# A change to a kernel

A Trainium2 kernel in raw Bass. Each change is traced through the code before it is run; then its result is given, and at the end why.

## The inputs

The reference program's inputs, by name, type and shape:

~~~text
x: float32 [8, 128, 128]
ctx_1024: float32 [8, 120, 128]
L0_attn_Wqkv: float32 [384, 128]
L0_attn_Wg: float32 [16, 128]
L0_attn_bg: float32 [16]
L0_attn_Wb: float32 [16, 128]
L0_attn_bb: float32 [16]
L0_attn_Wout: float32 [128, 128]
L0_xattn_Wq: float32 [128, 128]
L0_xattn_bq: float32 [128]
L0_xattn_Wk: float32 [128, 128]
L0_xattn_bk: float32 [128]
L0_xattn_Wv: float32 [128, 128]
L0_xattn_bv: float32 [128]
L0_xattn_Wo: float32 [128, 128]
L0_xattn_bo: float32 [128]
L0_ffn_W1: float32 [128, 512]
L0_ffn_b1: float32 [512]
L0_ffn_quantum_phases: float32 [512]
L0_ffn_quantum_weights_real: float32 [512]
L0_ffn_quantum_weights_imag: float32 [512]
L0_ffn_W2: float32 [512, 128]
L0_ffn_b2: float32 [128]
L1_attn_W_in: float32 [128, 512]
L1_attn_b_in: float32 [512]
L1_attn_W_x: float32 [256, 32]
L1_attn_b_x: float32 [32]
L1_attn_W_dt: float32 [256, 256]
L1_attn_b_dt: float32 [256]
L1_attn_W_out: float32 [256, 128]
L1_attn_b_out: float32 [128]
L1_attn_A_log: float32 [256, 16]
L1_attn_D_param: float32 [256]
L1_xattn_gamma_media: float32 [128]
L1_xattn_beta_media: float32 [128]
L1_xattn_gamma_lat: float32 [128]
L1_xattn_beta_lat: float32 [128]
L1_xattn_Wq: float32 [128, 1024]
L1_xattn_bq: float32 [1024]
L1_xattn_Wkv: float32 [128, 2048]
L1_xattn_bkv: float32 [2048]
L1_xattn_Wo: float32 [1024, 128]
L1_xattn_bo: float32 [128]
L1_ffn_W_r: float32 [128, 128]
L1_ffn_W_k: float32 [128, 128]
L1_ffn_W_v: float32 [128, 128]
L1_ffn_mu_r: float32 [128]
L1_ffn_mu_k: float32 [128]
~~~

## The kernel

This version passes the check below. Parts that the changes do not touch are left out, as marked.

~~~python
from contextlib import ExitStack
import numpy as np
import concourse.bass as bass
from concourse import mybir
F32 = mybir.dt.float32
BF16 = mybir.dt.bfloat16
ALU = mybir.AluOpType
ACT = mybir.ActivationFunctionType
AX = mybir.AxisListType
P = 128
B, T, D = 8, 128, 128
BT = B * T
# ... lines 13 to 64 left out
def decoder(nc, first, x, early, context, fold, late, rows, out):
    with ExitStack() as ctx:
        sems = {}
        def S(name):
            name = RIDES[name][0] if name in RIDES else name
            if name not in sems:
                sems[name] = ctx.enter_context(nc.semaphore(name))
            return sems[name]
# ... lines 73 to 116 left out
        ps = ctx.enter_context(nc.psum_tensor("ps", [P, 8 * BANK], F32))
# ... lines 118 to 134 left out
        def bank(k, n=1):
            return ps[:, k * BANK:(k + n) * BANK]
# ... lines 137 to 308 left out
        def _(ve):
# ... lines 310 to 462 left out
            then(nc.vector.tensor_reduce(parts[:, 1], prod_a[:, 0:C, ring].rearrange("p j c t i -> p (c t) i j"), AX.X, ALU.add))
            tt(osb.rearrange("p (i t) -> p t i", i=DH)[:, first * C:], parts[:, 0], parts[:, 1], ALU.add).then_inc(S("osb_last"), 1)
            def key_rows(n):
                ve.wait_ge(S("key0_mm"), n + 1)
                stt(key0[:, n * HB:(n + 1) * HB],
                    bank(n)[:, 0:HB * TC].rearrange("p (b t) -> p b t", b=HB)[:, :, 0:NK], W("bk0"),
                    W("mask_k").unsqueeze(1).to_broadcast([P, HB, NK]), ALU.add, ALU.mult).then_inc(S("key0"), 1)
            def value_rows(n):
                ve.wait_ge(S("val0_mm"), n + 1)
                tt(val0[0:NK, n * HB:(n + 1) * HB], bank(6 + n)[0:NK].rearrange("p (b c) -> p b c", b=HB),
                   W("mask_v")[0:NK].unsqueeze(1).to_broadcast([NK, HB, D]), ALU.mult).then_inc(S("val0"), 1)
            def half(g):
                return range(g * HB, (g + 1) * HB)
            def normal(n, g, k):
                norm_finish(n, g, half(g), landing(g, k), xrow[:, n % 2])
            ve.wait_ge(S("o_rows_mm"), DH)
            nc.vector.tensor_copy(ot[:, 0:512].rearrange("p (n i) -> p n i", i=DH),
                                  bank(6, 2).rearrange("p (i n) -> p n i", i=DH)[:, 0:P // 2]).then_inc(S("o_rows"), 1)
            ve.wait_ge(S("o_cols_mm"), HB)
            nc.vector.tensor_copy(otT[:, 0:512], bank(4)).then_inc(S("o_cols"), 1)
            landed(1, 0, 2)
            key_rows(0)
            normal(1, 0, 2)
            key_rows(1)
            landed(1, 1, 3)
            value_rows(0)
            value_rows(1)
            def by_head(ap, g):
                return ap[:, g * HB:(g + 1) * HB].unsqueeze(2).to_broadcast([P, HB, NM, H])
            s2m, s2d, s2r = (ap.rearrange("p (b h) -> p b h", h=H) for ap in (s2_max, s2_den, s2_rden))
            s2e, s2p = (ap.rearrange("p (b m h) -> p b m h", b=B, h=H) for ap in (s2_e, s2_p))
            def shifted(g):
                h = slice(g * HB, (g + 1) * HB)
                ve.wait_ge(S("score0"), (g + 1) * HB)
                sc = bank(2 + g).rearrange("p (b n) -> p b n", b=HB)[:, :, 0:NK]
                then(nc.vector.tensor_reduce(s2m[:, h], sc.rearrange("p b (m h) -> p b h m", h=H), AX.X, ALU.max))
                tt(s2e[:, h], sc.rearrange("p b (m h) -> p b m h", h=H), by_head(s2m, g),
                   ALU.subtract).then_inc(S("score0_shift"), 1)
            def probabilities(g):
                h = slice(g * HB, (g + 1) * HB)
                ve.wait_ge(S("exp0"), g + 1)
# ... lines 504 to 511 stand in the diff
            landed(2, 0, 2)
            normal(2, 0, 2)
            landed(2, 1, 3)
            normal(2, 1, 3)
            def fraction(k):
                ve.wait_ge(S("angle"), 2 * (k + 1))
                if k >= 2:
                    ve.wait_ge(S("fraction"), k - 1)
                whole, turns = s3_t[:, k % 2], s3_ang[:, k]
                then(ts(whole, turns, ROUND, None, ALU.add))
                stt(turns, whole, ROUND, turns, ALU.subtract, ALU.subtract).then_inc(S("fraction"), 1)
            def gate3(k):
                ve.wait_ge(S("sine"), k + 1)
                for m in range(2):
                    f = 2 * (k % 2) + m
                    ang = s3_ang[:, k, m * 512:(m + 1) * 512]
                    stt(ang, ang, s3_cf[:, f:f + 1], bank(s3_banks[k] + m), ALU.mult, ALU.add).then_inc(S("gated"), 1)
            def rectified(k):
                for m in range(2):
                    f = 2 * (k % 2) + m
                    ts(s3_act[1][:, f], s3_ang[:, k, m * 512:(m + 1) * 512], W("b1")[:, f:f + 1], 0.0,
                       ALU.add, ALU.max).then_inc(S("act3_second"), 1)
            def last_fraction(m):
                ve.wait_ge(S("angle"), 7 + m)
                ve.wait_ge(S("fraction"), 2 + m)
                at = slice(m * 512, (m + 1) * 512)
                whole, turns = s3_t[:, 1, at], s3_ang[:, 3, at]
                then(ts(whole, turns, ROUND, None, ALU.add))
                stt(turns, whole, ROUND, turns, ALU.subtract, ALU.subtract).then_inc(S("fraction"), 1)
            fraction(0)
            fraction(1)
            gate3(0)
            gate3(1)
            fraction(2)
            last_fraction(0)
            landed(3, 0, 0)
            last_fraction(1)
            normal(3, 0, 0)
            gate3(2)
            gate3(3)
            ve.wait_ge(S("gated"), 2 * NF)
# ... lines 553 to 564 left out
            stt(dtu[:, 0, h0], dtu[:, 0, h0], 1.0, bank(4), ALU.subtract, ALU.subtract).then_inc(S("dt_lost"), 1)
# ... lines 566 to 569 left out
            ve.wait_ge(S("dt_lost"), 1)
# ... lines 571 to 578 left out
                ve.wait_ge(S("b_mm"), q + 1)
                if s == 0 and q:
                    ve.wait_ge(S("dtu_ready"), q // NS)
                tt(chain(q), dtu[:, n, cols(g)], chain(q), ALU.mult).then_inc(S("drive"), 1)
            def scan_of(q):
                ve.wait_ge(S("fade"), q + 1)
                ve.wait_ge(S("drive"), q + 1)
                if q >= NBUF:
                    ve.wait_ge(S("read_out"), q - NBUF + 1)
                nc.vector.tensor_tensor_scan(hist[:, q % NBUF], fade[:, q % NFADE], chain(q), 0.0,
                                             ALU.mult, ALU.add).then_inc(S("scan"), 1)
            def gate_turned(m):
                ve.wait_ge(*after("y_back", m + 1))
                ve.wait_ge(S("gz"), m + 1)
                at = cols(m // 2)
                tt(yg[:, m % 2, at], y_back(m), gz[:, m % 2, at], ALU.mult).then_inc(S("y_gated"), 1)
            def variances(g):
                h = slice(g * HB, (g + 1) * HB)
                statistics(range(g * HB, (g + 1) * HB), sbuf_rows(0))
                latent_variance(g)
                ts(veps[:, h], mv[:, h, 1], EPS, None, ALU.add).then_inc(S("var"), 1)
            def normal4(g):
                norm_finish(4, g, range(g * HB, (g + 1) * HB), sbuf_rows(0), xrow[:, 0])
            def latents(g):
                ve.wait_ge(S("lat_rstd"), g + 1)
                for b in range(g * HB, (g + 1) * HB):
                    ts(kv_lat[:, b], xrow[:, 0, b], mv[:, b, 0:1], lat_rstd[:, b:b + 1], ALU.subtract, ALU.mult).then_inc(S("normed"), 1)
            def shift(u):
                sim = sim_bank(u)[:, 0:512].rearrange("p (h n) -> p h n", h=2)[:, :, 0:KV]
                ve.wait_ge(S("sim"), u + 1)
                nc.vector.tensor_reduce(s5_max[:, u % 2], sim, AX.X, ALU.max, negate=True).then_inc(S("sim_max"), 1)
            def inverse5(u):
                ve.wait_ge(S("exp5"), 2 * (u + 1))
                return nc.vector.reciprocal(s5_rden[:, u % 2], s5_den[:, u % 2])
            def normal5(u):
                then(inverse5(u))
                pr = s5_p[:, u % 2]
                tt(pr, pr, s5_rden[:, u % 2].unsqueeze(2).to_broadcast([P, 2, KV]), ALU.mult).then_inc(S("prob5"), 1)
            drive_of(0)
            for q in range(NQ):
                if q + 1 < NQ:
                    drive_of(q + 1)
# ... lines 621 to 627 stand in the diff
                if q == 21:
                    ve.wait_ge(*after("bc_mid", 1))
                    b_low(1)
                if q == 31:
                    gate_turned(0)
                if q == NK4 + 3:
                    gate_turned(1)
                if q == NK4 + 5:
                    landed(4, 0, 4)
                if q == NK4 + 20:
                    gate_turned(2)
                for u, (q_max, q_sum) in enumerate(((12, 14), (16, 18), (19, 21), (22, 24), (25, 27), (27, 29), (29, NS * 2))):
                    if q == NK4 + q_sum:
                        inverse5(u).then_inc(S("inverse5"), 1)
                    if q == NK4 + q_max:
                        shift(u)
            last = NQ - 1
            ve.wait_ge(S("scan"), NQ)
            ve.wait_ge(*c_ready(last))
            ve.wait_ge(S("seen_used"), last - NBUF + 1)
            tt(seen[:, last % NBUF], hist[:, last % NBUF], c_wide[:, last % NBUF], ALU.mult).then_inc(S("read_last"), 1)
            def add5(b):
                ve.wait_ge(S("y5_part"), 4 * (b + 1))
                if b % HB == 0:
                    ve.wait_ge(S("residual"), 7 + b // HB)
                tt(xrow[:, 1, b], out5_bank(b), xres[:, b], ALU.add).then_inc(S("y5_out"), 1)
            def stat5(b):
                ve.wait_ge(S("y5_out"), b + 1)
                then(nc.vector.bn_stats(stats[:, b], xrow[:, 1, b]))
                then(nc.vector.bn_aggr(mv[:, b], stats[:, b]))
                for first, last in PARTS:
                    if b == last - 1:
                        ts(veps[:, first:last], mv[:, first:last, 1], EPS, None, ALU.add).then_inc(S("var"), 1)
            def finish5(part):
                norm_finish(5, part, range(*PARTS[part]), sbuf_rows(1), xrow[:, 1])
            def gated_residual(part):
                first, last = PARTS[part]
                h = slice(first * T, last * T)
                ve.wait_ge(S("recept"), part + 1)
                ve.wait_ge(S("kv_mm"), last)
                then(stt(gate6[:, h], gate6[:, h], 1.0, bank(key6[part])[:, 0:(last - first) * T], ALU.add, ALU.mult))
                then(stt(xrow[:, 0, first:last], gate6[:, h].rearrange("p (b c) -> p b c", c=D), 0.5,
# ... lines 670 to 713 left out
        def _(po):
# ... lines 715 to 848 left out
            def softplus(m, part):
                if part == 0:
                    po.wait_ge(S("dt_exp"), m + 1)
                    step(ts(kept_of(m), exp_of(m), 1.0, 1.0, ALU.mult, ALU.add))
                if part == 1:
                    join()
                    step(ts(kept_of(m), kept_of(m), 1.0, -1.0, ALU.mult, ALU.add))
                if part == 2:
                    join()
                    step(tt(kept_of(m), exp_of(m), kept_of(m), ALU.subtract))
                if part == 3:
                    join()
                    po.wait_ge(S("dt_relu"), m + 1)
                    step(tt(dt_of(m), dt_of(m), kept_of(m), ALU.add))
                if part == 4:
                    join()
                    po.wait_ge(S("dt_log"), m + 1)
                    tt(dt_of(m), dt_of(m), dt_l[:, m - 1], ALU.add).then_inc(S("dt"), 1)
                if part == 5:
                    po.wait_ge(S("dt"), m + 1)
                    tt(kept_of(m), dt_of(m), u4[:, m % 2, cols(m // 2)], ALU.mult).then_inc(S("dtu_ready"), 1)
            SOFTPLUS = {1: (1, 4, 5, 6, 10, 11), 2: (17, 18, 19, 20, 26, 28), 3: (24, 30, 32, 34, 36, 41)}
            def latent_scale(g):
                h = slice(g * HB, (g + 1) * HB)
                po.wait_ge(S("var"), halves(4, g))
                return tt(lat_rstd[:, h], lat_rstd[:, h], mhalf[:, h], ALU.pow)
            def scaled_latents(g, part):
                h = slice(g * HB, (g + 1) * HB)
                if part == 0:
                    po.wait_ge(S("turned"), 3 * B + HB * (g + 1))
                    step(tt(kv_lat[:, h], kv_lat[:, h], row_in[:, ROWS.index("g_lat")].unsqueeze(1).to_broadcast([P, HB, D]), ALU.mult))
                else:
                    join()
                    tt(kv_lat[:, h], kv_lat[:, h], row_in[:, ROWS.index("be_lat")].unsqueeze(1).to_broadcast([P, HB, D]),
                       ALU.add).then_inc(S("kv_lat"), 1)
            for q in range(NQ - 1):
                po.wait_ge(S("scan"), q + 1)
                po.wait_ge(*c_ready(q))
                if q >= NBUF:
                    po.wait_ge(S("seen_used"), q - NBUF + 1)
                tt(seen[:, q % NBUF], hist[:, q % NBUF], c_wide[:, q % NBUF], ALU.mult).then_inc(S("read_out"), 1)
# ... lines 890 to 896 stand in the diff
                    tt(fold_bo[:], fold_bo[:], row_in[:, ROWS.index("bo1")], ALU.add).then_inc(S("fold_bo"), 1)
                if q == NK4 + 5:
                    step(latent_scale(0))
                    then(ts(mean_rstd[:, 0:HB], mv[:, 0:HB, 0], -1.0, None, ALU.mult))
                    tt(lat_mean[:], mean_rstd[:, 0:HB], lat_rstd[:, 0:HB], ALU.mult).then_inc(S("lat_rstd"), 1)
                    power(4, 0)
                    po.wait_ge(S("rstd"), halves(4, 0))
                    tt(mean_rstd[:, 0:HB], mean_rstd[:, 0:HB], rstd[:, 0:HB], ALU.mult).then_inc(S("mean_rstd"), 1)
                if q == NK4 + 13:
                    scaled_latents(0, 0)
                if q == NK4 + 16:
                    scaled_latents(0, 1)
                if q == NK4 + 22:
                    po.wait_ge(S("fold_bo"), 1)
                    residual_half(5, 0, fold_bo[:])
                if q == NK4 + 25:
                    residual(4, 1, row_in[:, ROWS.index("b_out")])
            latent_scale(1).then_inc(S("lat_rstd"), 1)
            power(4, 1)
            scaled_latents(1, 0)
            scaled_latents(1, 1)
            residual_half(5, 1, fold_bo[:])
            ts(omm[:, 0:1], W("mu_k"), -1.0, 1.0, ALU.mult, ALU.add).then_inc(S("one_minus_mu"), 1)
            ts(omm[:, 1:2], W("mu_r"), -1.0, 1.0, ALU.mult, ALU.add).then_inc(S("one_minus_mu"), 1)
            po.wait_ge(S("one_minus_mu"), 2)
            for n, (w, mu) in enumerate((("w_k", "mu_k"), ("w_r", "mu_r"))):
                ts(w_now[:, n], W(w), W(mu), None, ALU.mult).then_inc(S("w_mixed"), 1)
                ts(w_prev[:, n], W(w), omm[:, n:n + 1], None, ALU.mult).then_inc(S("w_mixed"), 1)
            po.wait_ge(S("seen_used"), NQ)
            nc.gpsimd.memset(xpad[:, :, 0:1], 0.0).then_inc(S("xpad"), 1)
            for n, part in ORDER[ORDER.index((5, 0)):]:
                first, last = PARTS[part]
                po.wait_ge(S("var"), halves(n, part))
                tt(rstd[:, first:last], veps[:, first:last], mhalf[:, first:last], ALU.pow).then_inc(S("rstd"), 1)
        @block.scalar
        def _(ac):
            act = nc.scalar.activation
            tables = [0]
            def table_of(function):
                if tables[0]:
                    ac.wait_ge(S("table"), tables[0])
                act(table[:], ident[:, 0:1], function, bias=float(function == ACT.Ln)).then_inc(S("table"), 1)
                tables[0] += 1
            def columns_out(n, g):
                ac.wait_ge(S("turned"), (n - 1) * B + HB * (g + 1))
                act(xcol[:, g * HB:(g + 1) * HB], turned_bank(n, g).rearrange("p (b t) -> p b t", b=HB),
                    ACT.Copy).then_inc(S("xcol"), 1)
# ... lines 944 to 995 left out
                ac.wait_ge(S("o_mm"), NR * (g + 1) - g * NTAIL)
                act(osb.rearrange("p (i t) -> p i t", i=DH)[:, :, g * NR * C:g * NR * C + n],
                    bank(6 + g)[:, 0:n * DH].rearrange("p (t i) -> p i t", i=DH), ACT.Copy).then_inc(S("osb"), 1)
            for c in range(NC - 1):
                if c == NC - 2:
                    outputs_out(0)
                if c == 1:
                    ac.wait_ge(*after("u_first", 2))
                if c == NC - NP - 1:
                    ac.wait_ge(S("solved_last"), 1)
                    act(w_lent, X[:, lent, :, DH:], ACT.Copy).then_inc(S("w_ps"), 1)
                if c:
                    if c >= 3:
                        ac.wait_ge(S("u_ready"), 2 * (c - 2))
                    act(u_terms[:, c % 2, :, :, DH], X[:, c, :, 0:DH].rearrange("p t i -> p i t"), ACT.Copy).then_inc(S("u0_laid"), 1)
                    ac.wait_ge(S("state_ready"), 2 * c)
                else:
                    ac.wait_ge(S("state_zero"), 1)
                act(s_terms[:, c % 2, :, :, C], state[:, c], ACT.Copy, scale=gcum[:, c, C - 1:C]).then_inc(S("s_laid"), 1)
                if c < C:
                    raw_scores(c)
            ac.wait_ge(S("u_ready"), 2 * (NC - 3))
            act(u_terms[:, (NC - 1) % 2, :, :, DH], X[:, NC - 1, :, 0:DH].rearrange("p t i -> p i t"), ACT.Copy).then_inc(S("u0_laid"), 1)
            table_of(ACT.Exp)
            outputs_out(1)
            ac.wait_ge(S("o_rows"), 1)
            act(ot[:, 512:].rearrange("p (n i) -> p n i", i=DH),
                bank(6, 2).rearrange("p (i n) -> p n i", i=DH)[:, P // 2:], ACT.Copy).then_inc(S("o_rows_second"), 1)
            ac.wait_ge(S("o_cols_mm"), 2 * HB)
            act(otT[:, 512:], bank(5), ACT.Copy).then_inc(S("o_cols_second"), 1)
            def queries0(g):
                ac.wait_ge(S("q0_mm"), g + 1)
                act(s2_q[:, g * 512:(g + 1) * 512], bank(g), ACT.Identity, bias=W("bq0")).then_inc(S("q0"), 1)
            def exponentials0(g):
                e = s2_e[:, g * HB * NK:(g + 1) * HB * NK]
                ac.wait_ge(S("score0_shift"), g + 1)
                act(e, e, ACT.Exp, scale=float(DH) ** -0.5).then_inc(S("exp0"), 1)
            def turned0(g):
                ac.wait_ge(S("probT0_mm"), HB * (g + 1))
                act(s2_pT[0:NK, g * 512:(g + 1) * 512], bank(4 + g)[0:NK], ACT.Copy).then_inc(S("probT0"), 1)
            def mixed0(g):
                ac.wait_ge(S("o0_mm"), HB * (g + 1))
# ... lines 1038 to 1045 stand in the diff
            na = neg_a.rearrange("p n s -> p (n s)")
            act(na, W("a_log"), ACT.Exp).then_inc(S("neg_a"), 1)
            ac.wait_ge(S("neg_a"), 1)
            act(na, na, ACT.Copy, scale=-1.0).then_inc(S("neg_a"), 1)
            mixed0(0)
            ac.wait_ge(S("theta"), 1)
            table_of(ACT.Silu)
            act(s3_sin, s3_th, ACT.Sin).then_inc(S("theta_sin"), 1)
            turned0(1)
            mixed0(1)
            def angle(k, blocks=(0, 1)):
                for m in blocks:
                    f = 2 * (k % 2) + m
                    ac.wait_ge(S("hid_mm"), 2 * k + m + 1)
                    act(s3_ang[:, k, m * 512:(m + 1) * 512], bank(s3_banks[k] + m), ACT.Identity,
                        bias=s3_bias[:, f:f + 1], scale=0.1 / TWO_PI).then_inc(S("angle"), 1)
            def rectified(k):
                for m in range(2):
                    f = 2 * (k % 2) + m
                    ac.wait_ge(S("gated"), 2 * k + m + 1)
                    act(s3_act[0][:, f], s3_ang[:, k, m * 512:(m + 1) * 512], ACT.Relu,
                        bias=W("b1")[:, f:f + 1]).then_inc(S("act3"), 1)
            def sine(k):
                ac.wait_ge(S("fraction"), k + 1)
                act(s3_ang[:, k], s3_ang[:, k], ACT.Sin, scale=-2 * PI_F).then_inc(S("sine"), 1)
            columns_out(2, 0)
            angle(0)
            angle(1)
            columns_out(2, 1)
            sine(0)
            angle(2, (0,))
            sine(1)
            angle(2, (1,))
            rectified(0)
            rectified(1)
            angle(3)
            sine(2)
            for m in range(2):
                ac.wait_ge(S("fraction"), 4 + m)
                ins = act(s3_ang[:, 3, m * 512:(m + 1) * 512], s3_ang[:, 3, m * 512:(m + 1) * 512], ACT.Sin, scale=-2 * PI_F)
            ins.then_inc(S("sine"), 1)
            for m in range(2):
                ac.wait_ge(S("turned"), 2 * B + 2 * (m + 1))
                act(xcol[:, 2 * m:2 * m + 2], bank(4 - 3 * m)[:, 0:2 * T].rearrange("p (b t) -> p b t", b=2),
                    ACT.Copy).then_inc(S("xcol"), 1)
            def inner(n, g, k):
                ac.wait_ge(S("u_mm"), NH * g + n + 1)
                act(u4[:, n, cols(g)], bank(k), ACT.Silu, bias=W("b_in")[:, n:n + 1]).then_inc(S("u_in"), 1)
            def gate_in(n, g, k):
                ac.wait_ge(S("z_mm"), NH * g + n + 1)
                act(gz[:, n, cols(g)], bank(k), ACT.Silu, bias=W("b_in")[:, NH + n:NH + n + 1]).then_inc(S("gz"), 1)
            def rows_b(g, k):
                ac.wait_ge(S("xdbl_mm"), g + 1)
                act(bc_f[0:32, cols(g)], bank(k)[0:32], ACT.Identity, bias=W("b_x")[0:32]).then_inc(S("xdbl"), 1)
                act(bc_parts[0:32, cols(g)], bank(k)[0:32], ACT.Identity, bias=W("b_x")[0:32]).then_inc(S("bc_high"), 1)
            def step_abs(m, k, dst):
                ac.wait_ge(S("dt_mm"), m + 1)
                act(dst, bank(k), ACT.Abs, bias=W("b_dt")[:, m % 2:m % 2 + 1]).then_inc(S("dt_abs"), 1)
            def step_relu(m, k, dst):
                ac.wait_ge(S("dt_mm"), m + 1)
                act(dst, bank(k), ACT.Relu, bias=W("b_dt")[:, m % 2:m % 2 + 1]).then_inc(S("dt_relu"), 1)
            def step_exp(m, dst):
                ac.wait_ge(S("dt_abs"), m + 1)
                act(dst, dst, ACT.Exp, scale=-1.0).then_inc(S("dt_exp"), 1)
            def step_log(m, dst, src):
                ac.wait_ge(S("dt_exp"), m + 1)
                act(dst, src, ACT.Ln, bias=1.0).then_inc(S("dt_log"), 1)
            def block_of(tile, m):
                return tile[:, m % 2, cols(m // 2)]
            def fading(q):
                g, n, s = at_step(q)
                if s == 0:
                    ac.wait_ge(S("dt"), q // NS + 1)
                if q >= NFADE:
                    ac.wait_ge(S("scan"), q - NFADE + 1)
                act(fade[:, q % NFADE].rearrange("p (b t) -> p b t", t=T)[:, :, 1:],
                    dt[:, n, cols(g)].rearrange("p (b t) -> p b t", t=T)[:, :, 1:], ACT.Exp,
                    scale=neg_a[:, n, s:s + 1]).then_inc(S("fade"), 1)
            for n in range(NH):
                inner(n, 0, 4 + n)
# ... lines 1126 to 1135 stand in the diff
            ac.wait_ge(S("neg_a"), 2)
            fading(0)
            fading(1)
            fading(2)
            def latents_out(g):
                ac.wait_ge(S("turned"), 3 * B + HB * (g + 1))
                act(kvT[:, g * HB:(g + 1) * HB, TC:], bank(6 + g).rearrange("p (b t) -> p b t", b=HB), ACT.Identity,
                    bias=W("be_lat"), scale=W("g_lat")).then_inc(S("kvT_lat"), 1)
            def query_out(g, h):
                ac.wait_ge(S("q5_mm"), g * XH + h + 1)
                act(s5_q[g][h], query_bank(g, h), ACT.Identity,
                    bias=fold_bq[:, h:h + 1], scale=float(D) ** -0.5).then_inc(S("q5"), 1)
            def exponentials(u):
                ac.wait_ge(S("sim_max"), u + 1)
                if u >= 2:
                    ac.wait_ge(S("probT5_mm"), u - 1)
                for h in range(2):
                    act(s5_p[:, u % 2, h], sim_bank(u)[:, h * 256:h * 256 + KV], ACT.Exp, bias=s5_max[:, u % 2, h:h + 1],
                        accum_out=s5_den[:, u % 2, h:h + 1]).then_inc(S("exp5"), 1)
            def turned_out(u):
                ac.wait_ge(S("probT5_mm"), u + 1)
                if u >= 2:
                    ac.wait_ge(S("z5_mm"), u - 1)
                act(s5_pT[:, u % 2], turned5_bank(u), ACT.Copy).then_inc(S("probT5"), 1)
            def mixed_out(u):
                ac.wait_ge(S("z5_mm"), u + 1)
                if u >= 4:
                    ac.wait_ge(S("y5_part"), u - 3)
                act(s5_z[:, u % 4], mixed5_bank(u), ACT.Copy).then_inc(S("z5"), 1)
            def y_out(m):
                ac.wait_ge(S("seen_used"), (m + 1) * NS)
                act(yg[:, m % 2, cols(m // 2)], y_bank(m), ACT.Copy).then_inc(S("y0_out"), 1)
            def scaled5(u):
                ac.wait_ge(*after("inverse5", u + 1))
                for h in range(2):
                    ins = act(s5_p[:, u % 2, h], s5_p[:, u % 2, h], ACT.Copy, scale=s5_rden[:, u % 2, h:h + 1])
                ins.then_inc(S("prob5"), 1)
            def ahead(q):
                return min(2 * q + 3, q + 5) if q < 25 else max(29, q + 3)
            faded = 3
            for q in range(NQ):
                if q == 0:
                    step_abs(1, 6, block_of(dt_e, 1))
                    step_relu(1, 6, block_of(dt, 1))
# ... lines 1180 to 1185 left out
                if q == 5:
                    columns_out(3, 1)
# ... lines 1188 to 1192 left out
                if q == 15:
                    step_abs(2, 6, block_of(dt_e, 2))
                    step_relu(2, 6, block_of(dt, 2))
# ... lines 1196 to 1202 left out
                if q == 20:
                    step_abs(3, 4, block_of(dt_e, 3))
                    step_relu(3, 4, block_of(dt, 3))
# ... lines 1206 to 1301 left out
        def _(pe):
            mm, turn = nc.tensor.matmul, nc.tensor.transpose
            xT = W("xT").rearrange("p (b t) -> p b t", b=B)
            def stay_awake(n, k):
                for _ in range(n):
                    mm(bank(k)[:, 0:256], ident, W("w_qkvgb")[:, 0:256], start=True, stop=True)
# ... lines 1308 to 1339 left out
            for h in range(XH):
                mm(bank(6, 2)[:, h * D:(h + 1) * D], fq[:, h], fk[:, h], start=True, stop=True).then_inc(S("fold_qk_mm"), 1)
            pe.wait_ge(S("gates"), 2)
            pe.wait_ge(S("fold_qk"), 2)
            cells = NC * C * (C - 1) // 2
            gram_j = gram_q.rearrange("p (n j) -> p n j", j=DH)
            for k, (at, end) in enumerate(((0, cells), (cells, cells + NC * C))):
                pe.wait_ge(S("gram_q"), C - 1 + k)
                for j in range(DH):
                    ins = mm(bank(6 + k)[:, 0:end - at], ident, gram_j[:, at:end, j], start=(j == 0), stop=(j == DH - 1))
                ins.then_inc(S("att_mm"), 1)
            def residual_in(n, g, k):
                if n == 1:
                    pe.wait_ge(S("x_in"), 16)
                else:
                    pe.wait_ge(S("residual"), 2 * (n - 2) + g + 1)
                mm(bank(k), ident, xres[:, g * HB:(g + 1) * HB], start=True, stop=False)
            pe.wait_ge(S("att_raw"), C)
            pe.wait_ge(*after("u_first", 2))
            for c in range(0, NC - NTAIL, 4):
                if c == 5 * C:
                    pe.wait_ge(S("u_ready"), 2 * (NC - NP - 1))
                    residual_in(1, 0, 2)
                    residual_in(1, 1, 3)
                elif c < 7 * C:
                    stay_awake(10 if c == 6 * C else 2, 5)
                n_c = min(4, NC - NTAIL - c)
                at = c % NR * C * DH
                for n, (pr, terms) in enumerate(((prod_s, DH), (prod_a, C))):
                    pe.wait_ge(S("prods"), 2 * (c + n_c - 1) + n + 1)
                    for j in range(terms):
                        ins = mm(bank(6 + c // NR)[:, at:at + n_c * C * DH], ident,
                                 pr[:, j, c % NR:c % NR + n_c].rearrange("p c t i -> p (c t i)"),
                                 start=(n == 0 and j == 0), stop=(n == 1 and j == terms - 1))
                ins.then_inc(S("o_mm"), n_c)
            pe.wait_ge(S("fold_qk"), 2)
            pe.wait_ge(S("early_in"), 16)
            pe.wait_ge(S("u_ready"), 2 * (NC - 1))
            cT = W("ctxT").rearrange("p (b t) -> p b t", b=B)
            def key0_of(g):
                mm(bank(g)[:, 0:HB * TC], W("wk0"), W("ctxT")[:, g * HB * TC:(g + 1) * HB * TC],
                   start=True, stop=True).then_inc(S("key0_mm"), 1)
# ... lines 1382 to 1388 stand in the diff
            def turn_outputs(g):
                for b in range(g * HB, (g + 1) * HB):
                    turn(bank(4, 2)[:, b * T:(b + 1) * T], ot[:, b * D:(b + 1) * D], ident).then_inc(S("o_cols_mm"), 1)
            def project1(g):
                for b in range(g * HB, (g + 1) * HB):
                    mm(bank(2, 2)[:, b * D:(b + 1) * D], otT[:, b * T:(b + 1) * T], W("w_out0"),
                       start=False, stop=b % HB == HB - 1).then_inc(S("projected"), 1)
            pe.wait_ge(S("o_rows"), 1)
            turn_outputs(0)
            pe.wait_ge(S("o_rows_second"), 1)
            turn_outputs(1)
            pe.wait_ge(S("o_cols"), 1)
            project1(0)
            pe.wait_ge(S("o_cols_second"), 1)
            project1(1)
            for g in range(2):
                for b in range(g * HB, (g + 1) * HB):
                    ins = mm(bank(6, 2)[0:NK, b * D:(b + 1) * D], cT[:, b, 0:NK], W("wv0"), start=True, stop=True)
                ins.then_inc(S("val0_mm"), 1)
            def query0(g):
                pe.wait_ge(S("xcol"), g + 1)
                mm(bank(g), W("wq0"), xcol[:, g * HB:(g + 1) * HB], start=True, stop=True).then_inc(S("q0_mm"), 1)
            def scores0(g):
                pe.wait_ge(S("q0"), g + 1)
                for b in range(g * HB, (g + 1) * HB):
                    mm(bank(2, 2)[:, b * T:b * T + NK], s2_q[:, b * T:(b + 1) * T], key0[:, b],
                       start=True, stop=True).then_inc(S("score0"), 1)
            def turn_probabilities0(g):
                pe.wait_ge(S("prob0"), g + 1)
                for b in range(g * HB, (g + 1) * HB):
                    turn(bank(4, 2)[0:NK, b * T:(b + 1) * T], s2_p[:, b * NK:(b + 1) * NK], ident).then_inc(S("probT0_mm"), 1)
            def mix0(g):
                pe.wait_ge(S("probT0"), g + 1)
                pe.wait_ge(S("val0"), g + 1)
                for b in range(g * HB, (g + 1) * HB):
                    mm(bank(0, 2)[:, b * T:(b + 1) * T], val0[0:NK, b], s2_pT[0:NK, b * T:(b + 1) * T],
                       start=True, stop=True).then_inc(S("o0_mm"), 1)
            def project2(g):
                pe.wait_ge(S("o0"), g + 1)
                for b in range(g * HB, (g + 1) * HB):
                    mm(bank(2, 2)[:, b * D:(b + 1) * D], s2_oT[:, b * T:(b + 1) * T], W("wo0"),
                       start=False, stop=b % HB == HB - 1).then_inc(S("projected"), 1)
            turn_half(1, 0)
            pe.wait_ge(S("key0"), 1)
            stay_awake(2, 0)
            query0(0)
            pe.wait_ge(S("key0"), 2)
            stay_awake(2, 1)
            scores0(0)
            turn_half(1, 1)
            stay_awake(2, 1)
            query0(1)
            stay_awake(2, 0)
            scores0(1)
            turn_probabilities0(0)
            pe.wait_ge(S("score0_shift"), 1)
            residual_in(2, 0, 2)
            mix0(0)
            stay_awake(1, 6)
            project2(0)
            turn_probabilities0(1)
            residual_in(2, 1, 3)
            mix0(1)
            stay_awake(1, 6)
            project2(1)
            w2 = W("w2").rearrange("p (f c) -> p f c", f=NF)
            def hidden(k, blocks=(0, 1)):
                g = k // 2
                pe.wait_ge(S("xcol"), 2 + g + 1)
                for m in blocks:
                    f = 2 * (k % 2) + m
                    mm(bank(s3_banks[k] + m), W("w1")[:, f * P:(f + 1) * P], xcol[:, g * HB:(g + 1) * HB],
                       start=True, stop=True).then_inc(S("hid_mm"), 1)
            def project3(g, k):
                for first in (0, 2):
                    pe.wait_ge(*((S("act3"), first + 2) if g == 0 else after("act3_second", first + 2)))
                    for b in range(g * HB, (g + 1) * HB):
                        for f in (first, first + 1):
                            ins = mm(bank(k)[:, b % HB * D:(b % HB + 1) * D], s3_act[g][:, f, b % HB * T:(b % HB + 1) * T], w2[:, f],
                                     start=False, stop=(f == NF - 1 and b == (g + 1) * HB - 1))
                        if first:
                            ins.then_inc(S("projected"), 1)
            turn_half(2, 0)
            stay_awake(2, 1)
# ... lines 1473 to 1485 stand in the diff
            for b in range(HB):
                pe.wait_ge(S("normed"), normed(3, b + 1))
                turn(bank(4 - b // 2 * 3)[:, b % 2 * T:(b % 2 + 1) * T], xrow[:, 1, b], ident).then_inc(S("turned"), 1)
            for m in range(2):
                pe.wait_ge(S("xcol"), 5 + m)
                for n in range(NH):
                    ins = mm(bank(4 + n)[:, 2 * m * T:2 * (m + 1) * T], W("w_in")[:, n * P:(n + 1) * P], xcol[:, 2 * m:2 * m + 2],
                             start=True, stop=True)
                    if m:
                        ins.then_inc(S("u_mm"), 1)
            wx = W("w_x").rearrange("p (n s) -> p n s", n=NH)
            wdt = W("w_dt").rearrange("p (n d) -> p n d", n=NH)
            def narrow(g, k, n):
                return mm(bank(k)[0:32], wx[:, n], u4[:, n, cols(g)], start=(n == 0), stop=(n == NH - 1))
            def steps(m, k, n):
                return mm(bank(k), wdt[:, n, m % 2 * P:(m % 2 + 1) * P], u4[:, n, cols(m // 2)], start=(n == 0), stop=(n == NH - 1))
            pe.wait_ge(S("gated"), 6)
            for n in range(NH):
                pe.wait_ge(S("u_in"), n + 1)
                ins = steps(0, 0, n)
            ins.then_inc(S("dt_mm"), 1)
            pe.wait_ge(S("gated"), 2 * NF)
            for n in range(NH):
                ins = narrow(0, 2, n)
            ins.then_inc(S("xdbl_mm"), 1)
            residual_in(3, 1, 7)
            project3(1, 7)
            def widen_b(q):
                g, n, s = at_step(q)
                if q == 2:
                    pe.wait_ge(S("dt"), 1)
                if q >= 3:
                    pe.wait_ge(S("scan"), q - 2)
                if q == NK4:
                    pe.wait_ge(S("bc_parts"), 2)
                mm(chain(q), pick[:, s], bc_parts[0:96, cols(g)], start=True, stop=True).then_inc(S("b_mm"), 1)
            def skip_term(n, g):
                for b in range(HB):
                    mm(y_bank(n)[:, b * T:(b + 1) * T], u4[:, n, (g * HB + b) * T:(g * HB + b + 1) * T], diag_d[:, n],
                       start=(b == 0), stop=False)
            def accumulate(p):
# ... lines 1527 to 1610 left out
                    pe.wait_ge(S("normed"), normed(5, b + 1))
                    turn(bank(turned6[part])[:, (b - first) * T:(b - first + 1) * T], xrow[:, 1, b], ident).then_inc(S("turned"), 1)
            def keys6(part):
                first, last = PARTS[part]
                pe.wait_ge(*after("w_mixed", 4))
                pe.wait_ge(S("xpad"), part + 2)
                k6 = bank(key6[part])[:, 0:(last - first) * T]
                mm(k6, w_now[:, 0], xpad[:, first:last, 1:], start=True, stop=False)
                mm(k6, w_prev[:, 0], xpad[:, first:last, 0:T], start=False, stop=True).then_inc(S("k6_mm"), 1)
            def gates6(part, batches):
                first = PARTS[part][0]
                for b in batches:
                    r6 = bank(turned6[part])[:, (b - first) * D:(b - first + 1) * D]
                    mm(r6, xpad[:, b, 1:], w_now[:, 1], start=True, stop=False)
                    mm(r6, xpad[:, b, 0:T], w_prev[:, 1], start=False, stop=True).then_inc(S("r6_mm"), 1)
            def out6(part):
                first, last = PARTS[part]
                pe.wait_ge(S("k_act"), part + 1)
                for b in range(first, last):
                    mm(bank(key6[part])[:, (b - first) * D:(b - first + 1) * D], kact[:, b * T:(b + 1) * T], W("w_v"),
                       start=True, stop=True).then_inc(S("kv_mm"), 1)
            pe.wait_ge(S("bc_parts"), 1)
            pe.wait_ge(S("pick"), 1)
            pe.wait_ge(S("xdbl"), 1)
            widen_b(0)
            widen_b(1)
            for n in range(NH):
                ins = steps(1, 6, n)
            ins.then_inc(S("dt_mm"), 1)
            stay_awake(4, 3)
            pe.wait_ge(S("diag_d"), NH)
            for q in range(NQ):
                if q + 2 < NQ:
                    widen_b(q + 2)
                if q >= 2:
                    p = q - 2
                    if p % NS == 0:
                        skip_term(p // NS % NH, p // NK4)
                    accumulate(p)
                if q in (1, 2):
                    for h in range(4 * (q - 1), 4 * q):
                        mm(bank(4, 2)[:, h * D:(h + 1) * D], fold_v[:, h], fold_o[:, h], start=True, stop=True).then_inc(S("fold_vo_mm"), 1)
# ... lines 1653 to 1658 stand in the diff
                if q in (6, 7):
                    project4(q - 6, 1, q - 2, "u_mm")
                if q == 12:
                    pe.wait_ge(S("u_in"), 2 * NH)
                    pe.wait_ge(S("dt_relu"), 2)
                if q in (12, 13):
                    ins = steps(2, 6, q - 12)
                    if q == 13:
                        ins.then_inc(S("dt_mm"), 1)
                if q in (14, 15):
                    ins = narrow(1, 7, q - 14)
                    if q == 15:
                        ins.then_inc(S("xdbl_mm"), 1)
                if q in (17, 18):
                    ins = steps(3, 4, q - 17)
                    if q == 18:
                        ins.then_inc(S("dt_mm"), 1)
                if q == 20:
                    pe.wait_ge(S("dt_relu"), 3)
                    project4(NH, 0, 6, "z_mm")
                if q == 21:
                    pe.wait_ge(S("bc_high"), 2)
                    project4(NH + 1, 0, 7, "z_mm")
                if q == 22:
                    pe.wait_ge(S("y0_out"), 1)
                    project4(NH, 1, 0, "z_mm")
                if q == 23:
                    pe.wait_ge(S("dt_relu"), 4)
                    project4(NH + 1, 1, 4, "z_mm")
                if q == 28:
                    pe.wait_ge(S("gz"), 4)
                    pe.wait_ge(S("ctx_norm"), B)
                if q in (28, 29):
                    k = q - 28
                    for i in range(HB):
                        turn(bank(CTX_BANKS[k])[:, i * T:i * T + TC], kv_ctx[0:TC, k * HB + i],
                             ident[0:TC, 0:TC]).then_inc(S("ctxT5_mm"), 1)
                if q in (31, 32):
                    k = q - 31
                    pe.wait_ge(S("kvT_ctx"), k + 1)
                    for i in range(HB):
                        turn(bank(CTX_BANKS[k])[0:TC, i * D:(i + 1) * D], kvT[:, k * HB + i, 0:TC],
# ... lines 1701 to 1716 left out
                if NK4 + 5 <= q < NK4 + 7:
                    stay_awake(2, 6)
# ... lines 1719 to 1840 left out
~~~

## The check

Each version is built for the chip and then run in the instruction-level simulator with its race detector on. The run must end, and the outputs must be finite and agree with the reference within bounds. A version can fail by a data race, a semaphore race, a deadlock, NaN or inf, wrong values, a read of memory that it has not written, or a refusal by the build. The simulator fills memory that was never written with NaN and refuses most reads of bytes that still belong to an earlier tile.

## Change 1, to the kernel above

~~~diff
--- before.py
+++ after.py
@@ -504,8 +504,8 @@
                 then(nc.vector.tensor_reduce(s2d[:, h], s2e[:, h].rearrange("p b m h -> p b h m"), AX.X, ALU.add))
                 then(nc.vector.reciprocal(s2r[:, h], s2d[:, h]))
                 tt(s2p[:, h], s2e[:, h], by_head(s2r, g), ALU.mult).then_inc(S("prob0"), 1)
+            normal(1, 1, 3)
             shifted(0)
-            normal(1, 1, 3)
             probabilities(0)
             shifted(1)
             probabilities(1)
@@ -621,7 +621,7 @@
                 scan_of(q)
                 if q == 0:
                     landed(3, 1, 7)
-                if q == 3:
+                if q == 2:
                     normal(3, 1, 7)
                 if q == 18:
                     b_left(1).then_inc(S("bc_left"), 1)
@@ -890,7 +890,7 @@
                 for m in SOFTPLUS:
                     if q in SOFTPLUS[m]:
                         softplus(m, SOFTPLUS[m].index(q))
-                if q == 2:
+                if q == 0:
                     power(3, 1)
                 if q == NK4 + 9:
                     po.wait_ge(S("fold_bo_sum"), 1)
@@ -1038,8 +1038,8 @@
                 act(s2_oT[:, g * 512:(g + 1) * 512], bank(g), ACT.Identity, bias=W("bv0")).then_inc(S("o0"), 1)
             columns_out(1, 0)
             queries0(0)
+            columns_out(1, 1)
             exponentials0(0)
-            columns_out(1, 1)
             queries0(1)
             turned0(0)
             exponentials0(1)
@@ -1126,10 +1126,9 @@
             table_of(ACT.Exp)
             step_abs(0, 0, bank(4))
             step_exp(0, bank(4))
+            step_relu(0, 0, bank(0))
             rows_b(0, 2)
-            step_relu(0, 0, bank(0))
             table_of(ACT.Ln)
-            ac.wait_ge(S("dt_lost"), 1)
             step_log(0, bank(5), bank(4))
             table_of(ACT.Exp)
             ac.wait_ge(S("fade_zero"), 1)
@@ -1382,7 +1381,6 @@
             key0_of(0)
             key0_of(1)
             pe.wait_ge(S("osb"), 2)
-            stay_awake(3, 5)
             pe.wait_ge(S("osb_last"), 1)
             for i in range(DH):
                 turn(bank(6, 2)[:, i * P:(i + 1) * P], osb[:, i * T:(i + 1) * T], ident).then_inc(S("o_rows_mm"), 1)
@@ -1473,13 +1471,12 @@
             hidden(0)
             hidden(1)
             turn_half(2, 1)
-            stay_awake(3, 6)
             hidden(2)
             hidden(3)
             pe.wait_ge(S("gated"), 1)
             residual_in(3, 0, 0)
             project3(0, 0)
-            stay_awake(8, 1)
+            stay_awake(7, 1)
             def project4(n, g, k, sem):
                 mm(bank(k), W("w_in")[:, n * P:(n + 1) * P], xcol[:, g * HB:(g + 1) * HB],
                    start=True, stop=True).then_inc(S(sem), 1)
@@ -1653,6 +1650,8 @@
                 if q == 4:
                     pe.wait_ge(S("dt_relu"), 2)
                     turn_half(3, 1)
+                if q in (4, 5):
+                    stay_awake(2, 7)
                 if q == 6:
                     pe.wait_ge(S("xcol"), 7)
                     pe.wait_ge(S("fold_vo"), 2)
~~~

### Trace

1. The hunks in order:
 - Vector: `normal(1, 1, 3)` moves ahead of `shifted(0)` (bank 3, `normed`, `score0_shift`).
 - Vector: `normal(3, 1, 7)` at q=2 instead of 3 (bank 7, xrow slot 1).
 - Pool: `power(3, 1)` at q=0 instead of 2 (`var`, `rstd`).
 - Scalar: `columns_out(1, 1)` ahead of `exponentials0(0)` (`turned`, `xcol`).
 - Scalar: `step_relu(0, 0, bank(0))` ahead of `rows_b(0, 2)`; `ac.wait_ge(S("dt_lost"), 1)` removed before `step_log(0, bank(5), bank(4))`.
 - Tensor: `stay_awake(3, 5)` and `stay_awake(3, 6)` removed; 8 becomes 7 in bank 1; `stay_awake(2, 7)` added at q=4 and 5.

2. Can the stage-2 moves form a cycle? The tensor queue runs `scores0(0)`, then `turn_half(1, 1)`, `query0(1)`, `scores0(1)`. Vector now finishes `normal(1, 1, 3)` before waiting `score0` >= 4. Scalar does `queries0(0)` (`q0`=1), which lets `scores0(0)` write bank 2. `columns_out(1, 1)` waits `turned` >= 0*8+4*2 = 8, fed by `turn_half(1, 1)`, whose rows come from the earlier vector call. Then `exponentials0(0)` waits `score0_shift` >= 1, which vector reaches next. No cycle; `xcol` still counts (1,0) then (1,1).

3. Is bank 3 overwritten while normalised? `scores0(1)` needs `q0` >= 2, so `query0(1)`, so `xcol` 2, so the finished turn of group 1. The earlier read of bank 3 is still ahead of that write.

4. The q loop, with the stage-3 moves in it. Vector at q=0 issues `drive_of(1)`, `scan_of(0)`, `landed(3, 1, 7)`. Pool at q=0 waits `scan` >= 1, multiplies, then starts `power(3, 1)`, whose body is left out; the similar printed loop waits `var`. The residual and `project3(1, 7)` precede the tensor queue's loop, so `landed` can complete. Vector reaches `normal(3, 1, 7)` at q=2, after pool's q=0. Its scans 1 and 2 need `read_out` only from q >= NBUF. The printed lines show no cycle. The first softplus step is at q=1, its join at q=4, so the power no longer sits between them.

5. Does the new `stay_awake(2, 7)` overwrite live data? At q=4 it follows `turn_half(3, 1)`, which needs the normalised rows, hence the finished vector reads of bank 7. The bank of that turn is not printed; the wait for `dt_relu` >= 2 just before it is the release of bank 6 by `step_relu(1, 6, ...)`, consistent with bank 6. Next use of bank 7 is `narrow(1, 7, ...)` at q=14, with start=True. Operands `ident` and `w_qkvgb` are those of the later `stay_awake(2, 6)`. The result is unread.

6. The removed dummy matmuls carry no wait or increment, and their banks get fresh writes later: bank 5 by `turn_outputs`, bank 6 by later start=True groups. Nothing consumed them.

7. Does the relu swap matter? `step_abs(0, 0, bank(4))` already waited `dt_mm` >= 1 and read bank 0; `step_relu` follows it, behind `step_exp`'s wait for `dt_abs` >= 1, rewriting bank 0. `rows_b` touches bank 2 and other tiles. It closes.

8. What did `dt_lost` order? Vector issues `stt(dtu[:, 0, h0], dtu[:, 0, h0], 1.0, bank(4), ALU.subtract, ALU.subtract).then_inc(S("dt_lost"), 1)`, a read of bank 4 over all partitions. Scalar's `step_log(0, bank(5), bank(4))` reads the same bank after waiting only `dt_exp` >= 1, the increment of `step_exp`. `table_of(ACT.Ln)` waits only `table`; `rows_b` waits `xdbl_mm`, a tensor event from `narrow(0, 2, n)` that has no vector `dt_lost` behind it.

9. Could harmless values save it? Both are reads, so the bytes agree. The Trainium skill's PSUM page, however, lists ScalarE reads against VectorE reads in one bank and quadrant as a collision, with colliding reads returning wrong data. The passing code respects this elsewhere: scalar waits `o_rows` >= 1 before reading bank(6, 2), from which vector had copied the other half. Here all four quadrants of bank 4 are shared, with no edge left either way.

10. Is a later writer of bank 4 exposed? `fold_vo_mm` at q=1 follows `widen_b(2)`, which waits `dt` >= 1; vector's own `ve.wait_ge(S("dt_lost"), 1)` stands before the loop. That side appears ordered, though the `dt` line is left out.

11. The forecast is a PSUM bank conflict between scalar's log and vector's subtraction on bank 4. The table load and `rows_b` may keep the two apart in time, so a check by timing alone could miss it. The other moves close.

Verdict before the run: it fails with a data race (chance of passing: 33 in 100).

### Result

The version failed with a data race.

~~~text
PsumBankConflict: PSUM bank conflict (core 0): Activation READ(ps) and the earlier DVE READ(ps) both use PSUM bank 4, partitions 0-31, and nothing orders them: the earlier instruction is DVE instruction #401 and engine Activation is only synchronized with DVE instructions through #396.
Prior Instruction I-1074 : DVE TensorScalarPtr wait:S[dt_exp]>=1 out=[dt.float32@arena_set+6144:[[27000, 128], [1, 512]]] in=[dt.float32@ps_set+2048:[[4096, 128], [1, 512]], 1] op0=AluOpType.add reverse0=False op1=AluOpType.bypass reverse1=False apply_transpose=False is_tensor_scalar_addr=False is_scalar_tensor_tensor=False is_tensor_tensor_scan=False negate_second_output=False  update:S[vector_step]++1
Current Instruction I-2756 : ACT Activation wait:S[dt_exp]>=1 out=[dt.float32@ps_set+2560:[[4096, 128], [1, 512]]] in=[dt.float32@ps_set+2048:[[4096, 128], [1, 512]], 1, 1, 0] func=ActivationFunctionType.Ln  update:S[dt_log]++1
~~~

## Trying a fix

Step 8 found this missing edge. I-2756 is `step_log`'s Ln; its bank 4 partner I-1074, DVE #401, is an add in left-out lines, likely ahead of the `dt_lost` subtraction. Scalar knows DVE only through #396. Restoring the wait should cover both reads.

~~~diff
--- before.py
+++ after.py
@@ -1130,4 +1130,5 @@
             rows_b(0, 2)
             table_of(ACT.Ln)
+            ac.wait_ge(S("dt_lost"), 1)
             step_log(0, bank(5), bank(4))
             table_of(ACT.Exp)
~~~

The log starts only after the vector subtraction on bank 4 that raises `dt_lost`, so that read and the add, likely ahead of it, are finished. The vector side waits for `dt_exp`, which scalar raises before the restored wait, and `step_relu` now also precedes it, so no cycle shows. The risk left is a later fault hidden by this one, chiefly the new matmuls into bank 7 or the earlier `power(3, 1)`; both appear ordered. Chance of passing: 88 in 100.

The patched version passed the check.

The run confirms that the restored `dt_lost` wait orders both Vector reads before the log, and it bears out the guess that the add, in left-out lines, comes first. The patch cures the fault and gives up only the removal of that wait. The forecast's "`step_relu` now also precedes it" is no news: it did so before the change. No hunk was tested alone, and the patched version was not run on a chip.

## Why change 1 failed

The deciding rule is in the Trainium skill's PSUM page: two engines may not access one bank and quadrant at once, reads against reads included. Before the change, Scalar's wait for the increment on Vector's subtraction kept the log behind both Vector reads, since the add comes ahead of that subtraction; without that wait, one increment of `dt_exp` releases the Vector add and the log alike.

On a chip an overlap raises `PSUM_COLLISION` and colliding reads mostly return wrong data, so a run on a chip can go wrong when the reads coincide in time; that is not run.

The trace in hindsight. The forecast was right, and step 8 decided it, with step 9 supplying the read-against-read rule. The trace named the `stt` that increments `dt_lost`; the checker met an earlier Vector read of the same bank first.

Step 4 rested on left-out bodies of `power`, `norm_finish` and `landed`, step 5 on the unprinted banks of `turn_half(3, 1)`, `chain` and `y_bank`, and step 10 on the unprinted `dt` line for block 0 (m = 0). The pass of the patched version, which keeps every other edit, settles the doubts of steps 2 to 7 for the simulator only, and for the edits together.

To carry over. When a semaphore wait is removed before an engine's access to PSUM, check that every access by another engine to the same bank and quadrant is still ordered with it, directly or through other waits: on PSUM, even two reads by different engines with no order between them are a conflict.
